# A change to a kernel

A Trainium2 kernel in raw Bass. Each change is traced through the code before it is run; then its result is given, and at the end why.

## The inputs

The reference program's inputs, by name, type and shape:

~~~text
x: float32 [16, 56, 128]
ctx_1024: float32 [16, 1500, 128]
L0_attn_Wqk_t: float32 [128, 128]
L0_attn_Wv_t: float32 [128, 128]
L0_attn_Wo_t: float32 [128, 128]
L0_attn_tau_t: float32 [16, 1, 1]
L0_attn_Wqk_c: float32 [128, 128]
L0_attn_Wv_c: float32 [128, 128]
L0_attn_Wo_c: float32 [128, 128]
L0_attn_tau_c: float32 [8, 1, 1]
L0_attn_ln1_w: float32 [128]
L0_attn_ln1_b: float32 [128]
L0_attn_ln2_w: float32 [128]
L0_attn_ln2_b: float32 [128]
L0_attn_gamma1: float32 [128]
L0_attn_gamma2: float32 [128]
L0_xattn_wq: float32 [128, 128]
L0_xattn_bq: float32 [128]
L0_xattn_wk: float32 [128, 128]
L0_xattn_bk: float32 [128]
L0_xattn_wv: float32 [128, 128]
L0_xattn_bv: float32 [128]
L0_xattn_wo: float32 [128, 128]
L0_xattn_bo: float32 [128]
L0_ffn_gate_w: float32 [8, 128]
L0_ffn_wg: float32 [8, 512, 128]
L0_ffn_wu: float32 [8, 512, 128]
L0_ffn_wd: float32 [8, 128, 512]
~~~

## The kernel

This version passes the check below. Parts that the changes do not touch are left out, as marked.

~~~python
from contextlib import ExitStack
import numpy as np
import concourse.bass as bass
from concourse import mybir
F32 = mybir.dt.float32
F32R = mybir.dt.float32r
ALU = mybir.AluOpType
ACT = mybir.ActivationFunctionType
AX = mybir.AxisListType
B, N, D, S = 16, 56, 128, 1500
H, DH = 16, 8
CH, CD = 8, 16
E, I = 8, 512
EPS = 1e-5
PAIRS = B // 2
PITCH = 64
HQ = H * N
HALF = HQ // 2
KT, KR = 12, S // 12
KC = 3
KW = S // KC
# ... lines 22 to 27 left out
MATS = ["Wqk_t", "Wv_t", "Wo_t", "Wqk_c", "Wv_c", "Wo_c", "wq", "wk", "wv", "wo0", "wo1", "wo2", "wo3"]
ROWS = ["gamma1", "gamma2", "bv", "bo"]
COLS = ["ln1_w", "ln1_b", "ln2_w", "ln2_b", "bq", "bk", "tau_t", "tau_c"]
class Steps:
    def __init__(self, engine, sem):
        self.engine, self.sem, self.base, self.n = engine, sem, 0, 0
    def mark(self, instruction):
        instruction.then_inc(self.sem, 1)
        self.n += 1
    def wait(self):
        self.engine.wait_ge(self.sem, self.base + self.n)
    def again(self, engine):
        self.engine = engine
# ... lines 41 to 47 left out
def shape_constants():
    row = np.arange(128)
    ident = np.eye(128)
    head = (row[:, None] // DH == np.arange(H)[None, :]) * 1.0
# ... lines 52 to 57 left out
    before = np.broadcast_to((np.arange(E)[None, :] < np.arange(E)[:, None]) * 1.0, (128, E, E)).reshape(128, -1)
# ... lines 59 to 65 left out
    return np.concatenate(lots, axis=1), at
def build(nc, x_in, ctx_in, mats_in, rows_in, cols_in, gate_in, consts_in, const_at, wgu_in, wd_in, out):
    ctx = ExitStack()
    with ctx:
        def sb(name, shape, dt=F32):
            return ctx.enter_context(nc.sbuf_tensor(name, shape, dt))
        def sem(name):
            return ctx.enter_context(nc.semaphore(name))
        PS = ctx.enter_context(nc.psum_tensor("PS", [128, 8, 512], F32))
        X = sb("X", [128, PAIRS, D])
# ... lines 76 to 80 left out
        MAT = {n: mats[:, k, :] for k, n in enumerate(MATS)}
        ROW = {n: rows[:, k, :] for k, n in enumerate(ROWS)}
        COL = {n: cols[:, k:k + 1] for k, n in enumerate(COLS)}
        C = {n: consts[:, a:a + w] for n, (a, w) in const_at.items()}
# ... lines 85 to 88 left out
        T = sb("T", [128, PAIRS * 128])
# ... lines 90 to 100 left out
        def layernorm(dve, step, number, src, dst):
# ... lines 102 to 104 left out
            step.wait()
# ... lines 106 to 127 left out
        def later(n, first):
            return not isinstance(n, int) or n >= first
# ... lines 130 to 139 left out
        k_ready = sem("k_ready")
# ... lines 141 to 157 left out
        def project_values(pe, b, j, u, c, bank=MISC):
            if c == 0:
                pe.wait_ge(ctx_loaded[j], 16 * (u + 1))
            for t in range(4):
                k0 = KR * (4 * c + t)
                last = nc.tensor.matmul(bank[0:KR, 128 * t:128 * t + 128], ctxT[:, j, k0:k0 + KR], MAT["wv"],
                                        start=True, stop=True)
            last.then_inc(v_projected, 1)
        def read_keys(act, b, j, u, c):
            if c == 0:
                if later(b, 2):
                    act.wait_ge(stack_loaded[j], 16 * STACK_DMAS * u)
                    act.wait_ge(max_scored, QT7 * KC * (b - 1))
            if later(b, 1):
                act.wait_ge(k_lo_ready, KC * (b - 1) + c + 1)
            act.wait_ge(k_projected, KC * b + c + 1)
            k = slice(KW * c, KW * c + KW)
            nc.scalar.activation(k_hi[:, j, k], MISC[:, 0:KW], ACT.Identity, bias=COL["bk"])
            nc.scalar.activation(k_full[:, k], MISC[:, 0:KW], ACT.Identity, bias=COL["bk"]
                                 ).then_inc(k_ready, 1)
        def lower_keys(pool, b, j, u):
            if later(b, 2):
                pool.wait_ge(stack_loaded[j], 16 * STACK_DMAS * u)
            for c in range(KC):
                pool.wait_ge(k_ready, KC * b + c + 1)
                k = slice(KW * c, KW * c + KW)
                nc.gpsimd.tensor_tensor(k_lo[:, j, k], k_full[:, k], k_hi[:, j, k].bitcast(F32), ALU.subtract
                                        ).then_inc(k_lo_ready, 1)
        def read_values(dve, b, j, c, bank=MISC):
            dve.wait_ge(v_projected, KC * b + c + 1)
            if c == 0 and later(b, 2):
                dve.wait_ge(pv_done, KT * (b - 1))
            nc.vector.tensor_tensor(
                values[:, j, 4 * c:4 * c + 4, :, 0:2 * DH],
                bank[0:KR, :].rearrange("p (t g d) -> p t g d", t=4, g=H // 2),
                ROW["bv"][0:KR].rearrange("p (g d) -> p g d", g=H // 2).unsqueeze(1)
                .broadcast_to([KR, 4, H // 2, 2 * DH]), ALU.add).then_inc(v_ready, 1)
        s1 = ExitStack()
        def sb1(name, shape, dt=F32):
            return s1.enter_context(nc.sbuf_tensor(name, shape, dt))
        with s1:
            Z = sb1("Z", [128, PAIRS, D])
            Y = sb1("Y", [128, PAIRS, D])
            qkT = sb1("qkT", [128, PAIRS * 128])
            v_all = sb1("v_all", [N, B, D])
            coef = sb1("coef", [128, 3])
            scaled = sb1("scaled", [128, PAIRS * 128])
            squared = sb1("squared", [128, PAIRS * 128])
            qk_pair = sb1("qk_pair", [128, 2, 128])
            v_pair = sb1("v_pair", [N, 2, 2, D])
            q_block = sb1("q_block", [128, 2, 2, HQ])
            q_square = sb1("q_square", [128, 2, 2, HQ])
            row_max = sb1("row_max", [128, 2, H])
            row_sum = sb1("row_sum", [128, 2, H])
            probs = sb1("probs", [128, 2, HQ])
            probsT = sb1("probsT", [N, 2, H, 128])
# ... lines 214 to 222 stand in the diff
            y_ready = sem("y_ready")
            y_turned = sem("y_turned")
            y_copied = sem("y_copied")
            coef_ready = sem("coef_ready")
# ... lines 227 to 243 left out
            turned = sem("turned")
            turned_copied = [sem("turned_copied_0"), sem("turned_copied_1")]
            pv1_done = sem("pv1_done")
            pv1_copied = sem("pv1_copied")
# ... lines 248 to 255 stand in the diff
            gram_shifted = sem("gram_shifted")
            gram_exp = sem("gram_exp")
            gram_ready = sem("gram_ready")
            mixed = sem("mixed")
# ... lines 260 to 262 left out
            TURN = PS[0:N, 4:6, :]
            HEADS = PS[:, 6, :]
            OUT1 = PS[:, 7, 0:D]
            def batch_block(src, p, e):
                v = src[:, :].rearrange("q (b n) -> q b n", n=PITCH)
# ... lines 268 to 273 stand in the diff
                def _(sp):
                    sp.dma_start(X[:, :, :], x_in).then_inc(x_loaded, 16)
                    sp.dma_start(consts[:, :], consts_in).then_inc(consts_loaded, 16)
                    sp.dma_start(cols[:, :], cols_in).then_inc(consts_loaded, 16)
# ... lines 278 to 283 left out
                def _(pool):
# ... lines 285 to 289 left out
                    def blocks(p, j):
                        if later(p, 2):
                            pool.wait_ge(logits_done, p - 1)
                        nc.gpsimd.tensor_tensor(by_head(q_block[:, j, 0, :]), batch_block(scaled, p, 0), HEAD_MASK, ALU.mult)
                        for e in range(2):
                            last = nc.gpsimd.tensor_tensor(by_head(q_square[:, j, e, :]), batch_block(squared, p, e),
                                                           HEAD_MASK, ALU.mult)
                        last.then_inc(blocks_pool, 1)
                    for p in range(3):
                        blocks(p, p % 2)
                    def turn(p, j, u):
# ... lines 301 to 306 stand in the diff
                    nc.gpsimd.memset(values[:, :, :, :, :], 1.0).then_inc(cleared, 1)
                    lower_keys(pool, 1, 1, 0)
                @block.scalar
                def _(act):
                    act.wait_ge(consts_loaded, 48)
                    for c in range(2):
                        act.wait_ge(y_turned, c + 1)
                        nc.scalar.activation(T[:, c * 512:(c + 1) * 512], PS[:, c, :], ACT.Identity,
                                             bias=COL["ln1_b"], scale=COL["ln1_w"]).then_inc(y_copied, 1)
                    for c in range(2):
                        act.wait_ge(qk_projected, c + 1)
                        nc.scalar.copy(qkT[:, c * 512:(c + 1) * 512], PS[:, 2 + c, :]).then_inc(qk_read, 1)
                    act.wait_ge(qk_read, 2)
                    def copy_qk(p, j):
                        if later(p, 2):
                            act.wait_ge(logits_done, p - 1)
                        nc.scalar.copy(qk_pair[:, j, :], qkT[:, bass.ts(p, 128)]).then_inc(qk_copied, 1)
                    def copy_v(p, j):
                        nc.scalar.copy(v_pair[:, j, :, :], v_all[:, bass.ts(p, 2), :]).then_inc(v_copied, 1)
                    def exp(p, j):
                        act.wait_ge(shifted_ready, p + 1)
                        nc.scalar.activation(probs[:, j, :], probs[:, j, :], ACT.Exp).then_inc(exp_ready, 1)
                    copy_qk(0, 0)
                    copy_qk(1, 1)
                    for c in range(4):
                        act.wait_ge(v1_projected, c + 1)
                        nc.scalar.copy(v_all[:, 4 * c:4 * c + 4, :],
                                       PS[0:N, 4 + c, :].rearrange("p (b d) -> p b d", b=4)).then_inc(v_all_ready, 1)
# ... lines 335 to 338 left out
                    def turn(p, j, u):
                        if exists(p + 2, PAIRS):
                            copy_qk(p + 2, j)
                        for a in range(2):
                            act.wait_ge(turned, 2 * p + a + 1)
                            nc.scalar.copy(probsT[:, j, 8 * a:8 * a + 8, :], TURN.rearrange("p a (h n) -> p (a h) n", h=4)
# ... lines 345 to 348 left out
                        nc.scalar.copy(heads_out[:, j, :, :], HEADS.rearrange("p (e n) -> p e n", e=2)
                                       ).then_inc(pv1_copied, 1)
                        if exists(p + 2, PAIRS):
                            copy_v(p + 2, j)
                    pipelined(act, turn, PAIRS)
                    for c in range(KC):
# ... lines 355 to 375 stand in the diff
                                       PS[:, 2 * c:2 * c + 2, :].rearrange("p a (b d) -> p (a b) d", b=4)
                                       ).then_inc(mixed_copied, 1)
                @block.vector
                def _(dve):
# ... lines 380 to 382 left out
                    step.mark(layernorm(dve, step, 0, X, Z))
                    step.wait()
                    layernorm(dve, step, 1, Z, Y).then_inc(y_ready, 1)
# ... lines 386 to 392 stand in the diff
                    nc.vector.tensor_scalar(scaled[:, :], qkT[:, :], coef[:, 0:1], None, ALU.mult)
                    nc.vector.scalar_tensor_tensor(squared[:, :], qkT[:, :], coef[:, 1:2], qkT[:, :], ALU.mult, ALU.mult
                                                   ).then_inc(scaled_ready, 1)
                    def blocks(p, j):
                        if later(p, 2):
                            dve.wait_ge(logits_done, p - 1)
                        nc.vector.tensor_tensor(by_head(q_block[:, j, 1, :]), batch_block(scaled, p, 1), HEAD_MASK, ALU.mult
# ... lines 400 to 402 left out
                    def shift(p, j):
                        dve.wait_ge(logits_done, p + 1)
                        for a in range(2):
                            last = nc.vector.tensor_reduce(out=row_max[:, j, 8 * a:8 * a + 8], in_=logit_half(j, a),
                                                           axis=AX.X, op=ALU.max)
                        last.then_inc(max_done, 1)
                        dve.wait_ge(max_done, p + 1)
                        if later(p, 2):
                            dve.wait_ge(turned, 2 * (p - 1))
                        for a in range(2):
                            last = nc.vector.tensor_tensor(
                                by_head(probs[:, j, a * HALF:(a + 1) * HALF]), logit_half(j, a),
                                row_max[:, j, 8 * a:8 * a + 8].unsqueeze(2).broadcast_to([128, 8, N]), ALU.subtract)
                        last.then_inc(shifted_ready, 1)
                    def normalise(p, j):
                        dve.wait_ge(exp_ready, p + 1)
                        tile = by_head(probs[:, j, :])
                        nc.vector.tensor_reduce(out=row_sum[:, j, :], in_=tile, axis=AX.X, op=ALU.add).then_inc(sum_done, 1)
# ... lines 421 to 423 left out
                        nc.vector.tensor_tensor(tile, tile, row_sum[:, j, :].unsqueeze(2).broadcast_to([128, H, N]),
                                                ALU.mult).then_inc(probs_ready, 1)
                    nc.vector.tensor_copy(sel[:, 0, :], C["sel_hi"]).then_inc(out1_added, 1)
                    nc.vector.tensor_copy(sel[:, 1, :], C["sel_lo"])
                    nc.vector.tensor_copy(sel[:, 2, :], C["neg_ident"]).then_inc(sel_ready, 1)
                    dve.wait_ge(scaled_ready, 1)
                    for p in range(3):
                        blocks(p, p % 2)
                        if p == 0:
                            dve.wait_ge(weights_loaded, 32)
                            nc.vector.tensor_tensor(wo_scaled[:, 0, :], MAT["Wo_t"], ROW["gamma1"], ALU.mult)
                            step.mark(nc.vector.tensor_tensor(wo_scaled[:, 1, :], MAT["Wo_c"], ROW["gamma2"], ALU.mult))
                            step.wait()
                            for k in range(4):
                                last = nc.vector.tensor_scalar(wo_quarter[:, k, :], wo_scaled[:, 0, :],
                                                               C["quarter"][:, k:k + 1], None, ALU.mult)
# ... lines 440 to 442 left out
                    def add_heads(p):
                        dve.wait_ge(out1_done, p + 1)
                        nc.vector.tensor_tensor(Z[:, bass.ds(p, 1), :], Z[:, bass.ds(p, 1), :], OUT1.unsqueeze(1), ALU.add
                                                ).then_inc(out1_added, 1)
                    def turn(p, j, u):
# ... lines 448 to 451 left out
                        if later(p, 1):
                            add_heads(p - 1)
                        if exists(p + 1, PAIRS):
                            normalise(p + 1, 1 - j)
                    pipelined(dve, turn, PAIRS)
                    add_heads(PAIRS - 1)
# ... lines 458 to 469 stand in the diff
                        dve.wait_ge(gram_done, c + 1)
                        step.mark(nc.vector.scalar_tensor_tensor(
                            part, PS[:, 2 * c:2 * c + 2, :].rearrange("p a (b d) -> p (a b) d", b=4), coef[:, 2:3], mask,
                            ALU.mult, ALU.add))
                        step.wait()
                        step.mark(nc.vector.tensor_reduce(out=gmax[:, 8 * c:8 * c + 8], in_=part, axis=AX.X, op=ALU.max))
                        step.wait()
                        nc.vector.tensor_tensor(part, part, gmax[:, 8 * c:8 * c + 8].unsqueeze(2).broadcast_to([128, 8, D]),
                                                ALU.subtract).then_inc(gram_shifted, 1)
                    for c in range(2):
                        part, total = gram[:, 8 * c:8 * c + 8, :], gsum[:, 8 * c:8 * c + 8]
                        dve.wait_ge(gram_exp, c + 1)
                        step.mark(nc.vector.tensor_reduce(out=total, in_=part, axis=AX.X, op=ALU.add))
                        step.wait()
                        step.mark(nc.vector.reciprocal(total, total))
                        step.wait()
                        nc.vector.tensor_tensor(part, part, total.unsqueeze(2).broadcast_to([128, 8, D]), ALU.mult
# ... lines 487 to 490 left out
                    for c in range(2):
                        dve.wait_ge(outc_done, c + 1)
                        nc.vector.tensor_tensor(X[:, 4 * c:4 * c + 4, :], X[:, 4 * c:4 * c + 4, :],
# ... lines 494 to 498 left out
                def _(pe):
                    def turn_tokens():
                        for c in range(2):
                            for p in range(4):
                                last = nc.tensor.transpose(PS[:, c, 128 * p:128 * p + 128], Y[:, 4 * c + p, :], C["ident"])
# ... lines 504 to 508 left out
                    for c in range(2):
                        pe.wait_ge(y_copied, c + 1)
                        nc.tensor.matmul(PS[:, 2 + c, :], MAT["Wqk_t"], T[:, c * 512:(c + 1) * 512], start=True, stop=True
                                         ).then_inc(qk_projected, 1)
                    for b in range(B):
                        mm = nc.tensor.matmul(PS[0:N, 4 + b // 4, 128 * (b % 4):128 * (b % 4) + 128], Tb[:, b, 0:N],
                                              MAT["Wv_t"], start=True, stop=True)
                        if b % 4 == 3:
                            mm.then_inc(v1_projected, 1)
                    def logits(p, j, a, turned_half=False):
                        if a == 0:
# ... lines 520 to 522 left out
                            if later(p, 2):
                                pe.wait_ge(shifted_ready, p - 1)
                        for e in range(2):
                            nc.tensor.matmul(PS[PITCH * e:PITCH * e + PITCH, 2 * j + a, 0:HALF],
# ... lines 527 to 536 left out
                    def turn_probs(p, j, a):
                        for h in range(8):
                            last = nc.tensor.transpose(PS[0:N, 4 + h // 4, 128 * (h % 4):128 * (h % 4) + 128],
                                                       probs[:, j, (8 * a + h) * N:(8 * a + h + 1) * N], C["ident"])
                        last.then_inc(turned, 1)
                    def attend(p, j):
# ... lines 543 to 545 left out
                        for e in range(2):
                            for k in range(4):
                                last = nc.tensor.matmul(
                                    PS[32 * k:32 * k + 32, 6, 256 * e:256 * e + 256], v_pair[:, j, e, 32 * k:32 * k + 32],
                                    probsT[:, j, 4 * k:4 * k + 4, PITCH * e:PITCH * e + PITCH], start=True, stop=True)
                        last.then_inc(pv1_done, 1)
                    def project_heads(p, j):
# ... lines 553 to 556 left out
                        for k in range(4):
                            for e in range(2):
                                last = nc.tensor.matmul(PS[PITCH * e:PITCH * e + PITCH, 7, 0:D],
                                                        heads_out[:, j, e, PITCH * k:PITCH * k + PITCH], wo_quarter[:, k, :],
# ... lines 561 to 568 left out
                    def turn(p, j, u):
                        if later(p, 1):
# ... lines 571 to 582 left out
                    def first_keys(b):
                        for c in range(KC):
                            if b == 0 and c == 0:
                                pe.wait_ge(out1_added, PAIRS + 1)
                            else:
                                pe.wait_ge(k_ready, KC * b + c)
                            project_keys(pe, b, b, 0, c)
                    first_keys(0)
# ... lines 591 to 612 stand in the diff
                        project_values(pe, 0, 0, 0, c, (SPARE, MISC)[c])
                    for c in range(2):
                        pe.wait_ge(gram_ready, c + 1)
                        for g in range(8 * c, 8 * c + 8):
                            last = nc.tensor.matmul(PS[:, g // 4, 128 * (g % 4):128 * (g % 4) + 128], gram[:, g, :],
                                                    wo_scaled[:, 1, :], start=True, stop=True)
                        last.then_inc(mixed, 1)
                    pe.wait_ge(mixed_copied, 2)
                    pe.wait_ge(vc_ready, 2)
                    for c in range(2):
                        for p in range(4 * c, 4 * c + 4):
# ... lines 624 to 630 stand in the diff
        s2 = ExitStack()
        def sb2(name, shape, dt=F32):
            return s2.enter_context(nc.sbuf_tensor(name, shape, dt))
        with s2:
            MAX_SLOTS = [3, 2, 2, 2, 2, 2, 2, 2, 2, 2, 0, 0]
# ... lines 636 to 641 stand in the diff
            STACK_DMAS = 3 * GROUPS
            q_all = sb2("q_all", [128, B * PITCH])
            Y2 = q_all[:, :].rearrange("p (a d) -> p a d", a=PAIRS)
            q_hi = sb2("q_hi", [128, B * PITCH], F32R)
            q_lo = sb2("q_lo", [128, B * PITCH], F32R)
            k_stack = sb2("k_stack", [SHIFT_ROW + 1, 2, GROUPS, S], F32R)
            q_block_hi = sb2("q_block_hi", [128, 2, HQ], F32R)
            q_block_lo = sb2("q_block_lo", [128, 2, HQ], F32R)
            q_stack = sb2("q_stack", [128, 2, HQ], F32R)
            chunk_max = sb2("chunk_max", [128, QT7, KC])
            P = sb2("P", [KR, 3, HQ])
            ones_row = P[:, :, :].rearrange("p a n -> p (a n)")[0:1, 0:S]
            heads_sum = sb2("heads_sum", [128, 4 * N])
            heads_out2 = sb2("heads_out2", [128, 4 * N])
# ... lines 656 to 662 left out
            q_blocks = sem("q_blocks")
            q_selected = sem("q_selected")
            q_stacked = sem("q_stacked")
            max_taken = sem("max_taken")
# ... lines 667 to 675 left out
            OSUM = PS[:, 6, 0:4 * N]
            with nc.Block() as block:
                @block.sync
                def _(sp):
                    def load_stack(b, j):
                        if isinstance(b, int) and b < 2:
                            sp.wait_ge(k_lo_ready, KC * (b + 1))
# ... lines 683 to 694 left out
                    def period(b, j, u):
                        if exists(b + 2, B):
                            sp.wait_ge(cleared, 1)
                            sp.wait_ge(v_projected, KC * (b + 1))
                            load_ctx(sp, b + 2, j)
                        if exists(b + 1, B):
                            load_stack(b + 1, 1 - j)
                    pipelined(sp, period, B)
                @block.gpsimd
                def _(pool):
                    nc.gpsimd.memset(ones_row, 1.0).then_inc(ones_ready, 1)
                    layernorm_power(pool, 3)
# ... lines 707 to 716 stand in the diff
                    def period(b, j, u):
                        if exists(b + 2, B):
                            pool.wait_ge(q_selected, 2 * (b + 1))
                            blocks(b + 2, j)
                            lower_keys(pool, b + 2, j, u + 1)
                    pipelined(pool, period, B)
                @block.scalar
                def _(act):
                    for c in range(2):
                        act.wait_ge(y2_turned, c + 1)
                        nc.scalar.copy(T[:, c * 512:(c + 1) * 512], PS[:, c, :]).then_inc(y2_copied, 1)
                    def stack_queries(b, j, a):
                        if a == 0 and later(b, 2):
                            act.wait_ge(s_done, KT * (b - 1))
                        act.wait_ge(q_selected, 2 * b + a + 1)
                        nc.scalar.copy(q_stack[:, j, a * HALF:(a + 1) * HALF], MISC[:, 0:HALF]).then_inc(q_stacked, 1)
                    def exps(b, t):
                        act.wait_ge(s_done, KT * b + t + 1)
                        if later(b, 1) or t >= 3:
                            act.wait_ge(pv_done, KT * b + t - 2)
                        nc.scalar.activation(P[:, t % 3, :].rearrange("p (a n) -> p a n", a=2),
                                             PS[0:KR, 2 * (t % 2):2 * (t % 2) + 2, 0:HALF], ACT.Exp).then_inc(p_ready, 1)
                    def copy_sums(b):
                        act.wait_ge(pv_done, KT * (b + 1))
                        act.wait_ge(o_scaled, b + 1)
                        nc.scalar.copy(heads_sum[:, :], OSUM).then_inc(o_copied, 1)
                    for a in range(2):
                        stack_queries(0, 0, a)
                    def period(b, j, u):
                        for t in range(KT):
                            exps(b, t)
                            if exists(b + 2, B) and t in KEY_SLOTS:
                                read_keys(act, b + 2, j, u + 1, KEY_SLOTS.index(t))
                            if exists(b + 1, B) and t in STACK_SLOTS:
                                stack_queries(b + 1, 1 - j, STACK_SLOTS.index(t))
                            if t == 0 and later(b, 1):
                                copy_sums(b - 1)
                    pipelined(act, period, B)
                    copy_sums(B - 1)
                @block.vector
                def _(dve):
                    step = steps_of["dve"].again(dve)
                    layernorm(dve, step, 3, X, Y2).then_inc(y2_ready, 1)
                    dve.wait_ge(y2_ready, 1)
                    nc.vector.tensor_tensor(X[:, :, :], X[:, :, :], ROW["bo"].unsqueeze(1).broadcast_to([128, PAIRS, D]),
                                            ALU.add).then_inc(o_scaled, 1)
                    dve.wait_ge(q_projected, 2)
                    step.mark(nc.vector.tensor_scalar(q_all[:, :].rearrange("p (a n) -> p a n", a=2), PS[:, 2:4, :],
                                                      COL["bq"], DH ** -0.5, ALU.add, ALU.mult))
                    step.wait()
                    step.mark(nc.vector.tensor_copy(q_hi[:, :], q_all[:, :]))
                    step.wait()
                    nc.vector.tensor_tensor(q_lo[:, :], q_all[:, :], q_hi[:, :].bitcast(F32), ALU.subtract
                                            ).then_inc(q_split, 1)
# ... lines 771 to 777 stand in the diff
                        dve.wait_ge(max_taken, QT7 * KC * b + tiles.stop * KC)
                        if later(b, 1):
                            dve.wait_ge(q_selected, 2 * b)
                        nc.vector.tensor_reduce(out=max_col[:, tiles, SHIFT_ROW], in_=chunk_max[:, tiles, :], axis=AX.X,
                                                op=ALU.max).then_inc(max_ready, 1)
                    def take_chunks(b, j, chunks):
                        for n in chunks:
                            take_max(b, j, n)
                            for a in range(2):
                                if n == HALF_TILES[a].stop * KC - 1:
                                    join_max(b, a)
                    def invert(b, a):
                        half = slice(2 * N * a, 2 * N * a + 2 * N)
                        dve.wait_ge(den_done, b + 1)
                        nc.vector.reciprocal(heads_out2[:, half], MISC[:, half]).then_inc(den_inverted, 1)
                    def scale_heads(b):
                        dve.wait_ge(den_inverted, 2 * b + 2)
                        nc.vector.tensor_tensor(heads_out2[:, :], heads_out2[:, :], heads_sum[:, :], ALU.mult
                                                ).then_inc(o_scaled, 1)
                    def residual(b, j, u):
                        dve.wait_ge(out_done, b + 1)
                        r = slice(PITCH * j, PITCH * j + N)
                        nc.vector.tensor_tensor(X[r, bass.ds(u, 1), :], X[r, bass.ds(u, 1), :],
                                                MISC[r, 0:D].unsqueeze(1), ALU.add).then_inc(x2_ready, 1)
                    take_chunks(0, 0, range(QT7 * KC))
                    def period(b, j, u):
                        for t in range(KT):
                            first, rest = max_chunks(t)
                            if exists(b + 1, B):
# ... lines 807 to 809 left out
                            if later(b, 1):
# ... lines 811 to 816 left out
                            if exists(b + 1, B):
                                take_chunks(b + 1, 1 - j, rest)
                    pipelined(dve, period, B)
                    for a in range(2):
                        invert(B - 1, a)
                    scale_heads(B - 1)
                    residual(B - 1, 1, PAIRS - 1)
                @block.tensor
                def _(pe):
                    pe.wait_ge(y2_ready, 1)
                    for c in range(2):
                        for p in range(4):
                            last = nc.tensor.transpose(PS[:, c, 128 * p:128 * p + 128], Y2[:, 4 * c + p, :], C["ident"])
                        last.then_inc(y2_turned, 1)
                    for c in range(2):
                        pe.wait_ge(y2_copied, c + 1)
                        nc.tensor.matmul(PS[:, 2 + c, :], MAT["wq"], T[:, c * 512:(c + 1) * 512], start=True, stop=True
                                         ).then_inc(q_projected, 1)
                    released = [None]
                    def shared_bank(after):
                        if released[0]:
                            pe.wait_ge(*released[0])
# ... lines 839 to 852 stand in the diff
                        nc.tensor.matmul(MISC[:, 0:HALF], sel[:, 0, :], q_block_hi[:, j, cols_], start=True, stop=False)
                        c0, c1 = a * HALF, (a + 1) * HALF
                        for t in range(QT7):
# ... lines 856 to 861 left out
                    def scores(b, j, u, t):
# ... lines 863 to 865 left out
                        if later(b, 1) or t >= 2:
                            pe.wait_ge(p_ready, KT * b + t - 1)
                        if t == KT - 1 and exists(b + 2, B):
                            pe.wait_ge(k_lo_ready, KC * (b + 3))
                        for g in range(GROUPS):
                            o = g % 2 * GH * N
                            last = nc.tensor.matmul(PS[0:KR, 2 * (t % 2) + g // 2, o:o + GH * N],
                                                    k_stack[:, j, g, KR * t:KR * t + KR],
                                                    q_stack[0:SHIFT_ROW + 1, j, g * GH * N:(g + 1) * GH * N],
                                                    start=True, stop=True)
                        last.then_inc(s_done, 1)
                    def weigh(b, j, t):
                        pe.wait_ge(p_ready, KT * b + t + 1)
                        if t == 0:
                            if later(b, 1):
                                pe.wait_ge(o_copied, b)
                            pe.wait_ge(v_ready, KC * (b + 1))
                        for r in range(2):
                            for k in range(4):
                                g = 4 * r + k
                                last = nc.tensor.matmul(PS[32 * k:32 * k + 32, 6, 2 * N * r:2 * N * r + 2 * N],
                                                        values[:, j, t, g, :], P[:, t % 3, 2 * N * g:2 * N * g + 2 * N],
# ... lines 888 to 890 left out
                    def denominators(b):
                        pe.wait_ge(o_copied, b + 1)
                        shared_bank((den_inverted, 2 * b + 2))
                        nc.tensor.matmul(MISC[:, 0:4 * N], C["den"], heads_sum[:, :], start=True, stop=True
                                         ).then_inc(den_done, 1)
                    def project_out(b, j):
                        pe.wait_ge(o_scaled, b + 2)
                        shared_bank((x2_ready, b + 1))
                        for n in range(4):
                            last = nc.tensor.matmul(MISC[PITCH * j:PITCH * j + N, 0:D], heads_out2[:, N * n:N * n + N],
                                                    MAT[f"wo{n}"], start=(n == 0), stop=(n == 3))
                        last.then_inc(out_done, 1)
                    for n in range(QT7 * KC):
# ... lines 904 to 945 left out
        with s3:
# ... lines 947 to 991 left out
            with nc.Block() as block:
                @block.sync
                def _(sp):
# ... lines 995 to 1015 left out
                    sp.dma_start(out, X[:, :, :]).then_inc(stored, 16)
# ... lines 1017 to 1032 left out
                def _(act):
                    for c in range(2):
                        act.wait_ge(y3_turned, c + 1)
                        nc.scalar.copy(T_hi[:, 8 * c:8 * c + 8, :], PS[:, c, :].rearrange("p (b n) -> p b n", n=PITCH))
                        nc.scalar.copy(T[:, c * 512:(c + 1) * 512], PS[:, c, :]).then_inc(y3_copied, 1)
                    def round_weights(e, j, u):
# ... lines 1039 to 1041 left out
                        nc.scalar.copy(w_hi[:, j, :], w_gate_up[:, j, :]).then_inc(w_rounded, 1)
                    round_weights(0, 0, 0)
                    act.wait_ge(route_shifted, 1)
                    nc.scalar.activation(weight[:, :, :], weight[:, :, :], ACT.Exp).then_inc(route_exp, 1)
# ... lines 1046 to 1056 left out
                def _(dve):
                    step = steps_of["dve"].again(dve)
                    dve.wait_ge(x2_ready, B)
                    layernorm(dve, step, 4, X, Y3).then_inc(y3_ready, 1)
# ... lines 1061 to 1064 left out
                    step.wait()
# ... lines 1066 to 1070 left out
                    step.wait()
# ... lines 1072 to 1075 left out
                    step.wait()
                    step.mark(nc.vector.tensor_tensor(beats[:, :, :, :], beats[:, :, :, :], ties[:, :, :, :], ALU.add))
                    step.wait()
                    step.mark(nc.vector.tensor_reduce(out=rank[:, :, :], in_=beats[:, :, :, :], axis=AX.X, op=ALU.add))
                    step.wait()
# ... lines 1081 to 1083 left out
                    step.wait()
                    step.mark(nc.vector.tensor_reduce(out=weight_sum[:, :], in_=weight[:, :, :], axis=AX.X, op=ALU.add))
                    step.wait()
                    step.mark(nc.vector.reciprocal(weight_sum[:, :], weight_sum[:, :]))
                    step.wait()
                    step.mark(nc.vector.tensor_tensor(weight[:, :, :], weight[:, :, :],
                                                      weight_sum[:, :].unsqueeze(2).broadcast_to([128, PAIRS, E]), ALU.mult))
                    step.wait()
# ... lines 1092 to 1207 left out
~~~

## The check

Each version is built for the chip and then run in the instruction-level simulator with its race detector on. The run must end, and the outputs must be finite and agree with the reference within bounds. A version can fail by a data race, a semaphore race, a deadlock, NaN or inf, wrong values, a read of memory that it has not written, or a refusal by the build. The simulator fills memory that was never written with NaN and refuses most reads of bytes that still belong to an earlier tile.

## Change 1, to the kernel above

~~~diff
--- before.py
+++ after.py
@@ -214,9 +214,8 @@
             heads_out = sb1("heads_out", [128, 2, 2, 4 * PITCH])
             wo_quarter = sb1("wo_quarter", [128, 4, D])
             wo_scaled = sb1("wo_scaled", [128, 2, D])
-            qk2 = sb1("qk2", [128, PAIRS, D])
-            qk_c = sb1("qk_c", [128, PAIRS, D])
-            negsq_c = sb1("negsq_c", [128, PAIRS, D])
+            gram_left = sb1("gram_left", [128, B, D])
+            gram_right = sb1("gram_right", [128, B, D])
             gram = sb1("gram", [128, B, D])
             gmax = sb1("gmax", [128, B])
             gsum = sb1("gsum", [128, B])
@@ -248,8 +247,9 @@
             out1_done = sem("out1_done")
             out1_added = sem("out1_added")
             qkc_projected = sem("qkc_projected")
-            qkc_ready = sem("qkc_ready")
-            squares_c = sem("squares_c")
+            squares_ready = sem("squares_ready")
+            upper_ready = sem("upper_ready")
+            left_filled = sem("left_filled")
             vc_projected = sem("vc_projected")
             vc_ready = sem("vc_ready")
             gram_done = sem("gram_done")
@@ -268,6 +268,8 @@
                 return v[:, bass.ds(2 * p + e, 1), 0:N].broadcast_to([128, H, N])
             def by_head(tile):
                 return tile.rearrange("p (h n) -> p h n", n=N)
+            T2 = q_block[:, :, :, :].rearrange("p a e n -> p (a e n)")[:, 0:2 * B * PITCH].rearrange(
+                "p (b a n) -> p b a n", b=B, a=2)
             HEAD_MASK = C["head"].unsqueeze(2).broadcast_to([128, H, N])
             with nc.Block() as block:
                 @block.sync
@@ -301,6 +303,7 @@
                         if exists(p + 3, PAIRS):
                             blocks(p + 3, 1 - j)
                     pipelined(pool, turn, PAIRS)
+                    nc.gpsimd.memset(gram_left[:, :, :], -0.5).then_inc(left_filled, 1)
                     layernorm_power(pool, 2)
                     nc.gpsimd.memset(max_col[:, :, :].bitcast(F32), 0.0)
                     lower_keys(pool, 0, 0, 0)
@@ -355,21 +358,24 @@
                         read_keys(act, 0, 0, 0, c)
                     for c in range(2):
                         act.wait_ge(y_turned, c + 3)
-                        nc.scalar.activation(T[:, c * 512:(c + 1) * 512], PS[:, c, :], ACT.Identity,
-                                             bias=COL["ln2_b"], scale=COL["ln2_w"]).then_inc(y_copied, 1)
-                    for c in range(2):
+                        once = PS[:, c, :].rearrange("p (b n) -> p b n", n=PITCH).unsqueeze(2)
+                        nc.scalar.activation(T2[:, 8 * c:8 * c + 8, :, :], once.broadcast_to([128, B // 2, 2, PITCH]),
+                                             ACT.Identity, bias=COL["ln2_b"], scale=COL["ln2_w"]).then_inc(y_copied, 1)
+                    for c in range(4):
                         act.wait_ge(qkc_projected, c + 1)
-                        nc.scalar.copy(qk_c[:, 4 * c:4 * c + 4, :],
-                                       PS[:, 2 + c, :].rearrange("p (b d) -> p b d", b=4)).then_inc(qkc_ready, 1)
+                        r = slice(PITCH, 2 * PITCH)
+                        nc.scalar.activation(gram_right[r, 4 * c:4 * c + 4, :],
+                                             PS[r, 2 + c, :].rearrange("p (b d) -> p b d", b=4), ACT.Square
+                                             ).then_inc(squares_ready, 1)
                     for c in range(2):
                         act.wait_ge(vc_projected, c + 1)
-                        nc.scalar.copy(qkT[:, c * 512:(c + 1) * 512], PS[:, 4 + c, :]).then_inc(vc_ready, 1)
+                        nc.scalar.copy(qkT[:, c * 512:(c + 1) * 512], PS[:, 6 + c, :]).then_inc(vc_ready, 1)
                     for c in range(KC):
                         read_keys(act, 1, 1, 0, c)
-                    for c in range(2):
-                        act.wait_ge(gram_shifted, c + 1)
-                        nc.scalar.activation(gram[:, 8 * c:8 * c + 8, :], gram[:, 8 * c:8 * c + 8, :], ACT.Exp
-                                             ).then_inc(gram_exp, 1)
+                        if c < 2:
+                            act.wait_ge(gram_shifted, c + 1)
+                            nc.scalar.activation(gram[:, 8 * c:8 * c + 8, :], gram[:, 8 * c:8 * c + 8, :], ACT.Exp
+                                                 ).then_inc(gram_exp, 1)
                     for c in range(2):
                         act.wait_ge(mixed, c + 1)
                         nc.scalar.copy(gram[:, 8 * c:8 * c + 8, :],
@@ -386,7 +392,7 @@
                     dve.wait_ge(consts_loaded, 48)
                     nc.vector.tensor_scalar(coef[:, 0:1], COL["tau_t"], 2.0 / DH ** 0.5, None, ALU.mult)
                     nc.vector.tensor_scalar(coef[:, 1:2], COL["tau_t"], -1.0 / DH ** 0.5, None, ALU.mult)
-                    nc.vector.tensor_scalar(coef[:, 2:3], COL["tau_c"], 1.0 / N ** 0.5, None, ALU.mult
+                    nc.vector.tensor_scalar(coef[:, 2:3], COL["tau_c"], 2.0 / N ** 0.5, None, ALU.mult
                                             ).then_inc(coef_ready, 1)
                     dve.wait_ge(coef_ready, 1)
                     dve.wait_ge(qk_read, 2)
@@ -458,12 +464,15 @@
                     dve.wait_ge(out1_added, PAIRS + 1)
                     layernorm(dve, step, 2, Z, Y).then_inc(y_ready, 1)
                     step.mark(nc.vector.tensor_tensor(X[:, :, :], X[:, :, :], Z[:, :, :], ALU.add))
-                    for c in range(2):
-                        dve.wait_ge(qkc_ready, c + 1)
-                        tiles = slice(4 * c, 4 * c + 4)
-                        nc.vector.tensor_scalar(qk2[:, tiles, :], qk_c[:, tiles, :], 2.0, None, ALU.mult)
-                        nc.vector.scalar_tensor_tensor(negsq_c[:, tiles, :], qk_c[:, tiles, :], -1.0, qk_c[:, tiles, :],
-                                                       ALU.mult, ALU.mult).then_inc(squares_c, 1)
+                    dve.wait_ge(left_filled, 1)
+                    step.mark(nc.vector.memset(gram_left[PITCH // 2:PITCH, :, :], 0.0))
+                    step.wait()
+                    for c in range(4):
+                        dve.wait_ge(qkc_projected, c + 1)
+                        for side, r in ((gram_right, PITCH), (gram_left, N)):
+                            last = nc.vector.tensor_copy(side[0:r, 4 * c:4 * c + 4, :],
+                                                         PS[0:r, 2 + c, :].rearrange("p (b d) -> p b d", b=4))
+                        last.then_inc(upper_ready, 1)
                     mask = C["block"].unsqueeze(1).broadcast_to([128, 8, D])
                     for c in range(2):
                         part = gram[:, 8 * c:8 * c + 8, :]
@@ -591,22 +600,26 @@
                     pe.wait_ge(y_ready, 2)
                     turn_tokens()
                     pe.wait_ge(y_copied, 4)
-                    for p in range(PAIRS):
-                        mm = nc.tensor.matmul(PS[:, 2 + p // 4, 128 * (p % 4):128 * (p % 4) + 128],
-                                              T[:, 128 * p:128 * p + 128], MAT["Wqk_c"], start=True, stop=True)
-                        if p % 4 == 3:
+                    for b in range(B):
+                        twice = T2[:, b, :, :].rearrange("p a n -> p (a n)")
+                        mm = nc.tensor.matmul(PS[:, 2 + b // 4, 128 * (b % 4):128 * (b % 4) + 128], twice, MAT["Wqk_c"],
+                                              start=True, stop=True)
+                        if b % 4 == 3:
                             mm.then_inc(qkc_projected, 1)
-                    for c in range(2):
-                        nc.tensor.matmul(PS[:, 4 + c, :], MAT["Wv_c"], T[:, c * 512:(c + 1) * 512], start=True, stop=True
+                    pe.wait_ge(k_ready, KC)
+                    for c in range(2):
+                        nc.tensor.matmul(PS[:, 6 + c, :], MAT["Wv_c"], T2[:, 8 * c:8 * c + 8, 0, :], start=True, stop=True
                                          ).then_inc(vc_projected, 1)
-                    pe.wait_ge(squares_c, 2)
-                    for e in range(2):
-                        for p in range(PAIRS):
-                            r = slice(PITCH * e, PITCH * e + N)
-                            o = PS[:, 2 * e + p // 4, 128 * (p % 4):128 * (p % 4) + 128]
-                            nc.tensor.matmul(o, qk2[r, p, :], qk_c[r, p, :], start=True, stop=False)
-                            last = nc.tensor.matmul(o, C["ones"][r, :], negsq_c[r, p, :], start=False, stop=True)
-                        last.then_inc(gram_done, 1)
+                    for b in range(B):
+                        if b % 4 == 0:
+                            pe.wait_ge(squares_ready, b // 4 + 1)
+                            pe.wait_ge(upper_ready, b // 4 + 1)
+                        r = slice(0, PITCH + N)
+                        mm = nc.tensor.matmul(PS[:, b // 4, 128 * (b % 4):128 * (b % 4) + 128], gram_left[r, b, :],
+                                              gram_right[r, b, :], start=True, stop=True)
+                        if b % 8 == 7:
+                            mm.then_inc(gram_done, 1)
+                    pe.wait_ge(vc_ready, 2)
                     first_keys(1)
                     pe.wait_ge(k_ready, 2 * KC)
                     for c in range(2):
@@ -624,7 +637,8 @@
                             for e in range(2):
                                 last = nc.tensor.matmul(
                                     PS[PITCH * e:PITCH * e + PITCH, 4 + c, 128 * (p % 4):128 * (p % 4) + 128],
-                                    qkT[:, 128 * p + PITCH * e:128 * p + PITCH * e + PITCH], gram[:, 8 * e + p, :], start=True, stop=True)
+                                    qkT[:, 128 * p + PITCH * e:128 * p + PITCH * e + PITCH], gram[:, 2 * p + e, :],
+                                    start=True, stop=True)
                         last.then_inc(outc_done, 1)
                     pe.wait_ge(v_ready, 1)
                     project_values(pe, 0, 0, 0, 2, SPARE)
@@ -636,6 +650,8 @@
             KEY_SLOTS, VALUE_SLOTS, STACK_SLOTS, DEN_SLOT, OUT_SLOT = [0, 2, 4], [1, 3, 5], [8, 10], 6, 9
             HALF_TILES = [slice(0, -(-HALF // 128)), slice(-(-HALF // 128), QT7)]
             assert sum(MAX_SLOTS) == QT7 * KC
+            def max_bank(b, j, n):
+                return 4 + (j + n) % 2 if later(b, 1) else n % 6
             def max_chunks(t):
                 n = list(range(sum(MAX_SLOTS[:t]), sum(MAX_SLOTS[:t + 1])))
                 return n[:1], n[1:]
@@ -707,10 +723,10 @@
                     def blocks(b, j):
                         for part, dst in ((q_hi, q_block_hi), (q_lo, q_block_lo)):
                             q = part[:, :].bitcast(F32).rearrange("p (b n) -> p b n", n=PITCH)[:, bass.ds(b, 1), 0:N]
-                            last = nc.gpsimd.tensor_tensor(dst[:, j, :].rearrange("p (h n) -> p h n", h=H),
-                                                           q.broadcast_to([128, H, N]),
-                                                           C["head"].unsqueeze(2).broadcast_to([128, H, N]), ALU.mult)
-                        last.then_inc(q_blocks, 1)
+                            nc.gpsimd.tensor_tensor(dst[:, j, :].rearrange("p (h n) -> p h n", h=H),
+                                                    q.broadcast_to([128, H, N]),
+                                                    C["head"].unsqueeze(2).broadcast_to([128, H, N]), ALU.mult
+                                                    ).then_inc(q_blocks, 1)
                     pool.wait_ge(q_split, 1)
                     blocks(0, 0)
                     blocks(1, 1)
@@ -771,7 +787,7 @@
                     def take_max(b, j, n):
                         dve.wait_ge(max_scored, QT7 * KC * b + n + 1)
                         nc.vector.tensor_reduce(out=chunk_max[:, n // KC, n % KC:n % KC + 1],
-                                                in_=PS[:, 4 + (j + n) % 2, 0:KW], axis=AX.X, op=ALU.max
+                                                in_=PS[:, max_bank(b, j, n), 0:KW], axis=AX.X, op=ALU.max
                                                 ).then_inc(max_taken, 1)
                     def join_max(b, a):
                         tiles = HALF_TILES[a]
@@ -839,14 +855,17 @@
                         released[0] = after
                     def max_scores(b, j, n):
                         if n == 0:
-                            pe.wait_ge(q_blocks, b + 1)
+                            pe.wait_ge(q_blocks, 2 * b + 1)
                             pe.wait_ge(k_ready, KC * (b + 1))
-                        if later(b, 1) or n >= 2:
+                        if later(b, 1):
                             pe.wait_ge(max_taken, QT7 * KC * b + n - 1)
+                        elif n >= 6:
+                            pe.wait_ge(max_taken, n - 5)
                         t, c = n // KC, n % KC
-                        nc.tensor.matmul(PS[:, 4 + (j + n) % 2, 0:KW], q_block_hi[:, j, 128 * t:128 * t + 128],
+                        nc.tensor.matmul(PS[:, max_bank(b, j, n), 0:KW], q_block_hi[:, j, 128 * t:128 * t + 128],
                                          k_hi[:, j, KW * c:KW * c + KW], start=True, stop=True).then_inc(max_scored, 1)
                     def select_queries(b, j, a):
+                        pe.wait_ge(q_blocks, 2 * b + 2)
                         pe.wait_ge(max_ready, 2 * b + a + 1)
                         shared_bank((q_stacked, 2 * b + a + 1))
                         cols_ = slice(a * HALF, (a + 1) * HALF)
~~~

### Trace

1. The hunks, in order.
- SBUF: `qk2`, `qk_c`, `negsq_c` go; `gram_left`, `gram_right` [128, 16, 128] come.
- Semaphores: `qkc_ready`, `squares_c` go; `squares_ready`, `upper_ready`, `left_filled` come.
- `T2`: a view [128, 16, 2, 64] over the first 2048 columns of `q_block`.
- GpSimd: `memset(gram_left, -0.5)`, increments `left_filled`.
- ScalarE: writes `T2`, each batch twice; Square of `PS[64:128, 2+c]` into `gram_right`, c = 0..3; the `qkT` copy reads banks 6, 7; gram Exp is interleaved with `read_keys`.
- `coef[:, 2:3]` doubles.
- VectorE: memset of `gram_left[32:64]`; copies from `PS[0:64, 2+c]` and `PS[0:56, 2+c]`; `upper_ready`.
- TensorE: projections into banks 2..5, values into banks 6, 7, one gram matmul per batch into banks 0..3, new waits.
- `gram` index becomes `2 * p + e`.
- `max_bank`; `q_blocks` increments twice per batch; new waits in `max_scores` and `select_queries`.

2. Space. Three tensors of 4 KiB per partition go and two of 8 KiB come, a growth of 4 KiB. The total cannot be formed, since several allocations are left out.

3. `T2` against earlier users of `q_block`. The view needs 2048 of 2·2·896 = 3584 columns, so it fits. The last readers are the logits matmuls, the last writers the `blocks` calls that they consume. ScalarE writes `T2` after `act.wait_ge(y_turned, c + 3)`. `turn_tokens` raises that after all logits matmuls, and the Trainium skill, TensorE page, states that matmuls start and end in program order. Input and output are both [128, 8, 2, 64]. TensorE reads after `pe.wait_ge(y_copied, 4)`, which closes the read.

4. `gram_left` writes. The GpSimd memset fills fresh bytes. `dve.wait_ge(left_filled, 1)` precedes the memset of rows 32..63, and `step.wait()` precedes the copies over rows 0..55. Result: rows 0..55 qk, 56..63 zero, 64..127 −0.5. `gram_right` gets rows 0..63 from VectorE and 64..127 from ScalarE. The matmul reads rows 0..119 of both, all written.

5. Values. The old logit was τ/√N · (Σ 2·q_i·q_j − Σ q_j²). The new one is 2τ/√N · (Σ q_i·q_j − 0.5·Σ q_j²) over rows 0..55 and 64..119, the same quantity. Rows 56..63 multiply zero by the padded tokens' projection, which the old code also computed from `T`. Batch b now lands at bank b // 4, slot b % 4, so `gram[:, b]` is batch b; the final matmul takes tokens 128p + 64e, batch 2p + e, matching `gram[:, 2 * p + e, :]`.

6. Two readers of banks 2..5. For each c, ScalarE reads partitions 64..127 and VectorE partitions 0..63 of bank 2+c, both released by `qkc_projected`, with nothing ordering them. Is this a collision? The Trainium skill, PSUM page, gives the unit as bank × 32-partition quadrant, and reports different quadrants of one bank running clean. ScalarE uses quadrants 2, 3, VectorE quadrants 0, 1. The page also warns that guarding by bank is the simpler rule; the pair passes only under the quadrant rule.

7. Projections into banks 4, 5. They follow `y_copied` ≥ 4, raised by ScalarE after its last `TURN` copies; they also follow VectorE's earlier reads through `y_ready` ≥ 2. Values go to banks 6, 7 after `pe.wait_ge(k_ready, KC)`. `MISC` and `SPARE` are defined in lines left out; if `MISC` is bank 7, that wait covers its three readers, and `pe.wait_ge(vc_ready, 2)` guards `first_keys(1)`.

8. Gram matmuls into banks 0..3. Banks 0, 1 were read by the `T2` activations, closed by `y_copied` ≥ 4. At b = 0 TensorE has waited `squares_ready`, `upper_ready` ≥ 1, so bank 2 is fully read. At b = 8 it writes bank 2 having waited ≥ 3; at b = 12 bank 3 having waited ≥ 4. Every write follows both readers of its bank.

9. VectorE's gram reads. `gram_done` is 1 after b = 7; VectorE reads banks 0, 1 while TensorE writes 2, 3. At c = 1 it reads banks 2, 3 after `gram_done` 2. No bank is shared.

10. Cycle through the interleaved Exp? ScalarE: `read_keys(1, c=0)`, Exp 0, `read_keys(c=1)`, Exp 1, `read_keys(c=2)`. `gram_shifted` 1 and 2 need only `gram_done`, raised before `first_keys(1)`. `read_keys(1, c)` needs `k_lo_ready` ≥ c+1 from `lower_keys(pool, 0, 0, 0)`, which needs `k_ready` ≤ 3. The GpSimd memset waits on nothing. TensorE's `vc_ready` 2 comes before ScalarE's `read_keys(1)`. No cycle forms. The `mixed` matmuls write banks 0, 1 after `gram_ready` 1, which VectorE raises after both shift trips.

11. `q_blocks`. `blocks(b)` leaves 2b+1 after the hi part and 2b+2 after the lo part. `max_scores` reads only `q_block_hi` and waits 2b+1; `select_queries` waits 2b+2. For b = 15 the counts are 31 and 32, the total raised. One engine increments, in order.

12. `max_bank` for b = 0, n = 0..20 (QT7 = 896/128 = 7, and `MAX_SLOTS` sums to 21). Banks are n % 6. Reuse: n = 6 waits `max_taken` ≥ 1 (chunk 0, bank 0); n = 20 waits ≥ 15 (chunk 14, bank 2). First use: banks 0, 1 were read by ScalarE's `y2_copied` copies, awaited by TensorE at counts 1 and 2. Banks 2, 3 were read by the `q_all` instruction, which precedes `q_split`, then `q_blocks` ≥ 1. Banks 4, 5 were already the targets, behind the same chain through VectorE.

13. Batch 0's last chunks against batch 1. Chunks 16, 17 hold banks 4, 5. With b = 1, j = 1, n = 0 writes bank 5 after `max_taken` ≥ 20, and n = 1 writes bank 4 after ≥ 21. Both cover chunks 16 and 17. If `b` is a loop variable, `later` gives true and the old banks apply on both engines.

14. Chunks 18, 19, 20 hold banks 0, 1, 2, which `scores(0, t)` writes. Do scores wait for VectorE's reads? `scores` reads `q_stack` over all four groups, both halves. `q_stacked` 2 follows `q_selected` 2, which follows `pe.wait_ge(max_ready, 2)`, raised by `join_max(0, 1)` after `max_taken` ≥ 21. The call order in lines 904 to 945 and the waits in 863 to 865 are left out; the data dependence requires both selections before the first scores matmul.

15. Weighing. No printed line leaves an access unordered, the counts meet, and the arithmetic matches. The riskiest new access is the simultaneous ScalarE and VectorE read of banks 2..5, closed by `r = slice(PITCH, 2 * PITCH)` against `PS[0:r, 2 + c, :]` with r ≤ 64. Next come the reuse of banks 0..2 in step 14 and the 4 KiB growth. The forecast is a pass.

Verdict before the run: it passes the check (chance of passing: 68 in 100).

### Result

The version passed the check.

## Why change 1 passed

A near version failed with a data race:

~~~text
PsumBankConflict: PSUM bank conflict (core 0): Activation READ(PS) and the earlier DVE READ(PS) both use PSUM bank 2, partitions 0-31, and nothing orders them: the earlier instruction is DVE instruction #161 and engine Activation is only synchronized with DVE instructions through #158.
Prior Instruction I-617 : DVE TensorCopy wait:S[qkc_projected]>=1 out=[dt.float32@gram_left_set:[[2048, 56], [1, 512]]] in=[dt.float32@PS_set+1024:[[4096, 56], [1, 512]]]  update:S[left_ready]++1
Current Instruction I-321 : ACT TensorCopy wait:S[qkc_projected]>=1 out=[dt.float32@gram_right_set:[[2048, 64], [1, 512]]] in=[dt.float32@PS_set+1024:[[4096, 64], [1, 512]]] 
~~~

From that version to this one (the hunks that bear on the fault; 2 others are left out):

~~~diff
--- before.py
+++ after.py
@@ -364,10 +364,8 @@
                     for c in range(4):
                         act.wait_ge(qkc_projected, c + 1)
-                        r = slice(0, PITCH)
-                        nc.scalar.copy(gram_right[r, 4 * c:4 * c + 4, :], PS[r, 2 + c, :].rearrange("p (b d) -> p b d", b=4))
                         r = slice(PITCH, 2 * PITCH)
                         nc.scalar.activation(gram_right[r, 4 * c:4 * c + 4, :],
                                              PS[r, 2 + c, :].rearrange("p (b d) -> p b d", b=4), ACT.Square
-                                             ).then_inc(right_ready, 1)
+                                             ).then_inc(squares_ready, 1)
                     for c in range(2):
                         act.wait_ge(vc_projected, c + 1)
@@ -472,6 +470,8 @@
                     for c in range(4):
                         dve.wait_ge(qkc_projected, c + 1)
-                        nc.vector.tensor_copy(gram_left[0:N, 4 * c:4 * c + 4, :],
-                                              PS[0:N, 2 + c, :].rearrange("p (b d) -> p b d", b=4)).then_inc(left_ready, 1)
+                        for side, r in ((gram_right, PITCH), (gram_left, N)):
+                            last = nc.vector.tensor_copy(side[0:r, 4 * c:4 * c + 4, :],
+                                                         PS[0:r, 2 + c, :].rearrange("p (b d) -> p b d", b=4))
+                        last.then_inc(upper_ready, 1)
                     mask = C["block"].unsqueeze(1).broadcast_to([128, 8, D])
                     for c in range(2):
~~~

The most exposed place is banks 2 to 5 after the `Wqk_c` projections. ScalarE and VectorE both wait only on `qkc_projected` and then read bank `2 + c`, with nothing ordering them.

The rule comes from the Trainium skill, "PSUM — Partial Sum Buffer". Two engines on one bank and one 32-partition quadrant collide, reads against reads included, while different quadrants of one bank were measured clean. The message agrees: it reports two reads and names a bank and a partition range.

Here `r = slice(PITCH, 2 * PITCH)` keeps ScalarE on partitions 64 to 127. `PS[0:r, 2 + c, :]`, with r equal to 64 or 56, keeps VectorE below partition 64.

The near version also had ScalarE copy the lower rows, under `r = slice(0, PITCH)`. That is I-321, 64 partitions into `gram_right`. I-617 is VectorE's 56-partition copy into `gram_left`. Both read `PS_set+1024`, which is bank 2 at 512 elements per bank, and both wait `qkc_projected>=1`, hence "bank 2, partitions 0-31". Moving that copy into VectorE's `for side, r in ...` loop leaves each quadrant with one reading engine.

The kernel before the change had no such pair: ScalarE alone read these projections out of PSUM, and VectorE read `qk_c` in SBUF after `qkc_ready`. On the chip: not run.

The trace in hindsight. Step 6 decided the case, and the near version's conflict falls on that pair of readers. For the build and the simulator, the result settles the 4 KiB growth of step 2 and the reuse of banks 0 to 2 in step 14. Several steps rested on left-out lines: step 3 on the `y_turned` increment, step 7 on a guess that `MISC` is bank 7, step 10 on the `gram_ready` increment, and step 14 on `GROUPS`, the waits in `scores` and the call order.

To carry over. When a change lets ScalarE and VectorE read one PSUM bank on the same producer semaphore, write down the 32-partition quadrants each instruction touches. A shared quadrant is a conflict even for two reads, unless a wait orders the two engines.
